# A change to a kernel

A Trainium2 kernel in raw Bass. Each change is traced through the code before it is run; then its result is given, and at the end why.

## The inputs

The reference program's inputs, by name, type and shape:

~~~text
x: float32 [4096, 128]
adj: float32 [4096, 4096]
L0_gnn_W: float32 [128, 256]
L0_gnn_b: float32 [128]
L1_gnn_W: float32 [128, 128]
L1_gnn_b: float32 [128]
L2_gnn_W_msg: float32 [128, 128]
L2_gnn_b_msg: float32 [128]
L2_gnn_W_ih: float32 [384, 128]
L2_gnn_W_hh: float32 [384, 128]
L2_gnn_b_ih: float32 [384]
L2_gnn_b_hh: float32 [384]
L3_gnn_W1: float32 [128, 128]
L3_gnn_b1: float32 [128]
L3_gnn_W2: float32 [128, 128]
L3_gnn_b2: float32 [128]
~~~

## The kernel

This version passes the check below. Parts that the changes do not touch are left out, as marked.

~~~python
import concourse.bass as bass
from concourse import mybir
from contextlib import ExitStack
P = 128
N = 4096
BLK = 512
TPB = BLK // P
NB = N // BLK
NT = N // P
LAYERS = 5
UK = 2
UNITS = N // P // UK
SLOTS = 8
STAGED = 4
TOPK = 4
GSLOTS = 4
(IDENT, W_SELF, W_NEIGH, W_L1, W_MSG, W_IR, W_IZ, W_IN, W_HR, W_HZ, W_HN, W_LAP1, W_LAP2,
 ROW_L1, ROW_LAP1, ROW_LAP2) = range(16)
(C_L0, C_MSG, C_IR, C_IZ, C_IN, C_HR, C_HZ, C_HN) = range(8)
PACK = 16 * P + 8
class Steps:
    def __init__(self, eng, sem):
        self.eng, self.sem, self.base, self.n = eng, sem, 0, 0
    def add(self, ins):
        ins.then_inc(self.sem, 1)
        self.n += 1
    def value(self):
        return self.base + self.n
    def settle(self):
        self.eng.wait_ge(self.sem, self.value())
    def turn(self, base):
        self.base, self.n = base, 0
def behind_units(at_units, steps):
    groups = {}
    for u, step in zip(at_units, steps):
        groups.setdefault(u, []).append(step)
    return {u: lambda group=group: [step() for step in group] for u, group in groups.items()}
def loaded_value(q, u):
    return 16 * (UNITS // SLOTS * q + u // SLOTS + 1)
WHOLE = {1: (3, 7, 11, 15), 2: (3, 7, 11, 15), 3: (3, 7, 11, 15), 4: (7, 15)}
WHOLE_BESIDE_SCANS = (*range(10), 14, 15)
SPLIT_FIRST = (7, 10, 14)
def whole_units(p, b):
    at_start = isinstance(b, int) and b == 0
    if p == 0:
        return [u for u in range(UNITS) if at_start or u not in SPLIT_FIRST]
    return WHOLE_BESIDE_SCANS if p == 4 and at_start else WHOLE[p]
def split_units(p, b):
    return [u for u in range(UNITS) if u not in whole_units(p, b)]
def staged_slot(p, b, u):
    return split_units(p, b).index(u) % STAGED
def split_count(p, b, u):
    ahead = sum(len(split_units(a, c)) for a in range(p) for c in range(NB))
    if not isinstance(b, int) or b > 0:
        ahead = len(split_units(p, 0)) + len(split_units(p, 1)) * (b - 1) + ahead
    return ahead + split_units(p, b).index(u) + 1
def before(p, b):
    return (p, b - 1) if not isinstance(b, int) or b > 0 else (p - 1, NB - 1)
def used_before(p, b, u):
    slot, same = staged_slot(p, b, u), [x for x in split_units(p, b) if x < u]
    if not any(staged_slot(p, b, x) == slot for x in same):
        p, b = before(p, b)
        same = split_units(p, b)
    held = [x for x in same if staged_slot(p, b, x) == slot]
    return UNITS * (NB * p + b) + held[-1] + 1 if held else None
def whole_count(p, u):
    return sum(len(WHOLE[a]) for a in range(1, p)) + WHOLE[p].index(u) + 1
def gnn_stack(nc, x_in, at_in, pack_in, scaled_rows, out):
    fp32, bf16, u32 = mybir.dt.float32, mybir.dt.bfloat16, mybir.dt.uint32
    ALU, ACT = mybir.AluOpType, mybir.ActivationFunctionType
    ctx = ExitStack()
    with ctx:
        def sb(name, shape, dt=fp32):
            return ctx.enter_context(nc.sbuf_tensor(name, shape, dt))
        def sem(name):
            return ctx.enter_context(nc.semaphore(name))
        r32 = mybir.dt.float32r
        place = [(nc.sbuf_base + 31) // 32 * 32]
        def at(name, shape, dt, offset):
            return nc.alloc_sbuf_tensor_at(name, shape, dt, offset=offset)
        def take(name, kib):
            place[0] += kib * 1024
            ctx.enter_context(nc.sbuf_tensor(name, [P, kib * 256], fp32))
            return place[0] - kib * 1024
# ... lines 85 to 92 left out
        X = sb("X", [P, NB, TPB, P])
        G_last = at("G_last", [P, NB, TPB, P], fp32, last_at)
        G_first_hi = at("G_first_hi", [P, len(SPLIT_FIRST), UK, P], r32, last_at)
        G_first_lo = at("G_first_lo", [P, len(SPLIT_FIRST), UK, P], r32, last_at + 8192)
        HT = sb("HT", [P, NB, BLK])
        ring = sb("ring", [P, SLOTS, UK, BLK])
        A_hi = sb("A_hi", [P, STAGED, UK, BLK], r32)
        A_lo = sb("A_lo", [P, STAGED, UK, BLK], r32)
        G_whole = sb("G_whole", [P, 4, UK, P])
        pack = sb("pack", [P, PACK])
        colsum = sb("colsum", [P, TPB, BLK])
        rows_T = sb("rows_T", [P, BLK])
        gate_z = colsum[:, 2, :]
        cand = colsum[:, 3, :]
        nat = sb("nat", [P, TPB, P])
        folded = nat[:, :, :].rearrange("p t f -> p (t f)")
# ... lines 109 to 112 left out
        meanvar = sb("meanvar", [P, 2, TPB, 2])
        std = sb("std", [P, 2, TPB])
        rstd = sb("rstd", [P, TPB])
        degree = sb("degree", [P, NB, TPB])
        deg_pair = sb("deg_pair", [P, 2, TPB])
        deg_root = sb("deg_root", [P, 2, TPB])
        inv_root = sb("inv_root", [P, NB, 2, TPB])
        ssum = sb("ssum", [P, TPB])
        norm = sb("norm", [P, TPB])
        neg_sq = sb("neg_sq", [P, NT])
        sq_aug = colsum[0:3, :, :].bitcast(bf16).rearrange("p t (b n) -> p (t b) n", n=BLK)
        part_hi = sb("part_hi", [3, BLK], bf16)
        part_mid = sb("part_mid", [3, BLK], bf16)
        rest = sb("rest", [3, BLK])
        mixed = sb("mixed", [3, BLK])
        ones3 = sb("ones3", [3, P], bf16)
        halves = sb("halves", [P, 3])
        ones = sb("ones", [P, 1])
        eps_ln = sb("eps_ln", [P, 1])
        eps_d2 = sb("eps_d2", [P, 1])
        gate_bias = sb("gate_bias", [P, 2])
        best = rows_T[:, 0:NT * 8].rearrange("p (t e) -> p t e", e=8)
        best_at = sb("best_at", [P, NT, 8], u32)
        picks = sb("picks", [P, GSLOTS, TOPK], u32)
        simil = sb("simil", [P, NT, TOPK])
        deg2 = sb("deg2", [P, NT])
        root2 = sb("root2", [P, NT])
        d2inv = sb("d2inv", [P, NT])
        ps = ctx.enter_context(nc.psum_tensor("ps", [P, 8, BLK], fp32))
        TB, GB, AUX = 2, 3, 4
        w = lambda i: pack[:, i * P:(i + 1) * P]
        col = lambda i: pack[:, 16 * P + i:16 * P + i + 1]
        ident = w(IDENT)
        flat = lambda t, b: t[:, b, :, :].rearrange("p t f -> p (t f)")
        pack_loaded, rest_loaded, consts_set = sem("pack_loaded"), sem("rest_loaded"), sem("consts_set")
        x_loaded = [sem(f"x_loaded{b}") for b in range(NB)]
        at_loaded = [sem(f"at_loaded{s}") for s in range(SLOTS)]
        used, summed = sem("used"), sem("summed")
        upper_ready, lower_ready = sem("upper_ready"), sem("lower_ready")
        whole_ready = sem("whole_ready")
        firsthi_ready, firstlo_ready = sem("firsthi_ready"), sem("firstlo_ready")
        rowsT_ready, nat_full = sem("rowsT_ready"), sem("nat_full")
        stats_ready, std_ready, hn_ready = sem("stats_ready"), sem("std_ready"), sem("hn_ready")
        hT_full, hTs_ready, g_full, g_ready = sem("hT_full"), sem("hTs_ready"), sem("g_full"), sem("g_ready")
        ghi_ready = sem("ghi_ready")
        raw_full, raw_ready = sem("raw_full"), sem("raw_ready")
        colsum_ready, degree_full = sem("colsum_ready"), sem("degree_full")
        pair_ready, root_ready, inv_ready = sem("pair_ready"), sem("root_ready"), sem("inv_ready")
        v_ready, ss_ready, ssmax_ready, norm_ready = sem("v_ready"), sem("ss_ready"), sem("ssmax_ready"), sem("norm_ready")
        gates_full, rz_ready, t_ready, n_ready, u_ready = (
            sem("gates_full"), sem("rz_ready"), sem("t_ready"), sem("n_ready"), sem("u_ready"))
        z_ready, zT_full, z2_ready, sqrow_full, aug_ready = (
            sem("z_ready"), sem("zT_full"), sem("z2_ready"), sem("sqrow_full"), sem("aug_ready"))
        ztile_ready, half_full, half_out, scanned = sem("ztile_ready"), sem("half_full"), sem("half_out"), sem("scanned")
        clamp_ready, dist_ready, simil_ready, deg2_ready, root2_ready = (
            sem("clamp_ready"), sem("dist_ready"), sem("simil_ready"), sem("deg2_ready"), sem("root2_ready"))
        last_ready, lasthi_ready, lastlo_ready = sem("last_ready"), sem("lasthi_ready"), sem("lastlo_ready")
        zss_ready, negsq_ready = sem("zss_ready"), sem("negsq_ready")
        d2_ready, scaled_ready = sem("d2_ready"), sem("scaled_ready")
        rows_stored = sem("rows_stored")
        gathered = [sem(f"gathered{s}") for s in range(GSLOTS)]
        picks_ready = sem("picks_ready")
        weighted, x_final, out_stored = sem("weighted"), sem("x_final"), sem("out_stored")
        bias_ready, dve_step = sem("bias_ready"), sem("dve_step")
        SPARES = 8
        spare = sb("spare", [P, 3 * SPARES])
        holds = [0]
        def hold(eng, semaphore, value):
            eng.wait_ge(semaphore, value)
            if isinstance(value, int):
                return
            holds[0] += 1
            at = lambda e: spare[:, e * SPARES + holds[0] % SPARES:e * SPARES + holds[0] % SPARES + 1]
            if eng is nc.vector:
                nc.vector.memset(at(0), 0.0)
            elif eng is nc.scalar:
                nc.scalar.activation(at(1), ones[:, :], ACT.Copy)
            else:
                nc.gpsimd.tensor_tensor(at(2), ones[:, :], ones[:, :], ALU.add)
        pair_bank = lambda c: (c + 4) % 8
        acc_bank = lambda p, b: b % 2 + (4 if p == 4 else 0)
        first_hn, first_hTs = (hn, nat), (hTs, rows_T)
        first_hT, first_G = (TB, AUX), (GB, AUX + 1)
        block = ctx.enter_context(nc.Block())
        @block.sync
        def _(sp):
            def load_x(b):
                sp.dma_start(X[:, b, :, :], x_in[:, b, :, :]).then_inc(x_loaded[b], 16)
            def load_unit(q, u):
                sp.dma_start(ring[:, u % SLOTS, :, :], at_in[q, u, :, :, :]).then_inc(at_loaded[u % SLOTS], 16)
            def load_first(b, u_from=0):
                for u in range(u_from, UNITS):
                    last = UNITS * b + u - SLOTS
                    sp.wait_ge(used, last + 1)
                    sp.wait_ge(summed, last + 1)
                    load_unit(b, u)
            def load_block(p, b):
                for u in range(UNITS):
                    (lp, lb), lu = ((p, b), u - SLOTS) if u >= SLOTS else (before(p, b), u + UNITS - SLOTS)
                    held = UNITS * (NB * lp + lb) + lu + 1
                    if lp == 0:
                        sp.wait_ge(used, held)
                        sp.wait_ge(summed, held)
                    elif lu in whole_units(lp, lb):
                        sp.wait_ge(used, held)
                    else:
                        sp.wait_ge(lower_ready, split_count(lp, lb, lu))
                    load_unit(b, u)
            load_x(0)
            sp.dma_start(pack[:, 0:3 * P], pack_in[:, 0:3 * P]).then_inc(pack_loaded, 16)
            load_x(1)
            for u in range(SLOTS):
                load_unit(0, u)
                if u + 2 < NB:
                    load_x(u + 2)
            sp.dma_start(pack[:, 3 * P:PACK], pack_in[:, 3 * P:PACK]).then_inc(rest_loaded, 16)
            load_first(0, SLOTS)
            with sp.Fori(1, NB) as b:
                load_first(b)
            for p in range(1, LAYERS - 1):
                load_block(p, 0)
                with sp.Fori(1, NB) as b:
                    load_block(p, b)
            def send(b):
                sp.wait_ge(x_final, b + 1)
                sp.dma_start(out[b, :, :, :], X[:, b, :, :]).then_inc(out_stored, 16)
            load_block(4, 0)
            load_block(4, 1)
            with sp.Fori(2, NB) as b:
                load_block(4, b)
                send(b - 2)
            send(NB - 2)
            send(NB - 1)
            sp.wait_ge(out_stored, 16 * NB)
        @block.tensor
        def _(pe):
            mm = nc.tensor.matmul
            def first_block(b, after):
                acc = ps[:, acc_bank(0, b), :]
                if isinstance(b, int):
                    pe.wait_ge(hTs_ready, 1)
                else:
                    pe.wait_ge(rowsT_ready, b - 1)
                mm(acc, w(W_SELF), HT[:, b, :], start=True, stop=False)
                for u in range(UNITS):
                    if isinstance(b, int) and u % 2 == 0:
                        pe.wait_ge(g_ready, u // 2 + 1)
                    if u in split_units(0, b):
                        i, slot = SPLIT_FIRST.index(u), staged_slot(0, b, u)
                        pe.wait_ge(firstlo_ready, len(SPLIT_FIRST))
                        pe.wait_ge(lower_ready, split_count(0, b, u))
                        for k in range(UK):
                            mm(acc, G_first_hi[:, i, k, :], A_hi[:, slot, k, :], start=False, stop=False)
                            mm(acc, G_first_hi[:, i, k, :], A_lo[:, slot, k, :], start=False, stop=False)
                            last = mm(acc, G_first_lo[:, i, k, :], A_hi[:, slot, k, :], start=False, stop=False)
                        last.then_inc(used, 1)
                        if u in after:
                            after[u]()
                        continue
                    pe.wait_ge(at_loaded[u % SLOTS], loaded_value(b, u))
                    for k in range(UK):
                        last = mm(acc, G_first[:, u // 2, u % 2 * UK + k, :], ring[:, u % SLOTS, k, :],
                                  start=False, stop=(u == UNITS - 1 and k == UK - 1))
                    last.then_inc(used, 1)
                    if u in after:
                        after[u]()
            def split_block(p, b, after):
                q = NB * p + b
                odd = 1 if p == 4 else p % 2
                acc = ps[:, acc_bank(p, b), :]
                pe.wait_ge(rowsT_ready, q - 1)
                for u in range(UNITS):
                    m, whole = u // 2, u in whole_units(p, b)
                    if isinstance(b, int):
                        if p == 4 and b == 0:
                            pe.wait_ge(last_ready if whole else lastlo_ready, m + 1)
                        elif p == 4:
                            pe.wait_ge(lastlo_ready, NB)
                        elif whole:
                            pe.wait_ge(whole_ready, whole_count(p, u))
                        else:
                            pe.wait_ge(g_ready, NB * p + m + 1)
                    if whole:
                        pe.wait_ge(at_loaded[u % SLOTS], loaded_value(q, u))
                    else:
                        pe.wait_ge(lower_ready, split_count(p, b, u))
                    for k in range(UK):
                        kk = u % 2 * UK + k
                        begin, end = u == 0 and k == 0, u == UNITS - 1 and k == UK - 1
                        if whole:
                            G = G_last[:, m, kk, :] if p == 4 else G_whole[:, WHOLE[p].index(u), k, :]
                            last = mm(acc, G, ring[:, u % SLOTS, k, :], start=begin, stop=end)
                        else:
                            slot = staged_slot(p, b, u)
                            hi, lo = A_hi[:, slot, k, :], A_lo[:, slot, k, :]
                            mm(acc, G_hi[odd][:, m, kk, :], hi, start=begin, stop=False)
                            mm(acc, G_hi[odd][:, m, kk, :], lo, start=False, stop=False)
                            last = mm(acc, G_lo[odd][:, m, kk, :], hi, start=False, stop=end)
                    last.then_inc(used, 1)
                    if u in after:
                        after[u]()
            def to_natural(p, b):
                q = NB * p + b
                if p == 2:
                    pe.wait_ge(u_ready, b + 1)
                    src = cand
                else:
                    pe.wait_ge(rowsT_ready, q + 1)
                    src = rows_T
                if p == 3 and not (isinstance(b, int) and b == 0):
                    pe.wait_ge(z2_ready, b)
                elif p == 4:
                    if not (isinstance(b, int) and b == 0):
                        pe.wait_ge(x_final, b)
                else:
                    pe.wait_ge(hTs_ready, q + NB)
                for n in range(TPB):
                    last = nc.tensor.transpose(ps[:, TB, n * P:(n + 1) * P], src[:, n * P:(n + 1) * P], ident)
                last.then_inc(nat_full, 1)
            def h_transposes(h):
                pe.wait_ge(hn_ready, h + 1)
                pe.wait_ge(hTs_ready, h)
                for n in range(TPB):
                    last = nc.tensor.transpose(ps[:, TB, n * P:(n + 1) * P], hn[:, n, :], ident)
                last.then_inc(hT_full, 1)
            def first_transposes(b):
                pe.wait_ge(hn_ready, b + 1)
                if b >= 2:
                    pe.wait_ge(hTs_ready, b - 1)
                for n in range(TPB):
                    last = nc.tensor.transpose(ps[:, first_hT[b % 2], n * P:(n + 1) * P],
                                               first_hn[b % 2][:, n, :], ident)
                last.then_inc(hT_full, 1)
            def first_operand(b):
                pe.wait_ge(hTs_ready, b + 1)
                if b >= 2:
                    pe.wait_ge(g_ready, b - 1)
                for n in range(TPB):
                    last = mm(ps[:, first_G[b % 2], n * P:(n + 1) * P],
                              first_hTs[b % 2][:, n * P:(n + 1) * P], w(W_NEIGH), start=True, stop=True)
                last.then_inc(g_full, 1)
            def operand(h, weight, raw=None):
# ... lines 355 to 359 left out
                last.then_inc(g_full, 1)
                if raw is not None:
                    for n in range(TPB):
                        last = mm(ps[:, AUX, n * P:(n + 1) * P], hTs[:, n * P:(n + 1) * P], w(raw),
                                  start=True, stop=True)
                    last.then_inc(raw_full, 1)
            def degree_sums(b):
                pe.wait_ge(colsum_ready, b + 1)
                if not (isinstance(b, int) and b == 0):
                    pe.wait_ge(pair_ready, b)
                for n in range(TPB):
                    last = mm(ps[:, AUX, n:n + 1], folded[:, n * P:(n + 1) * P], ones[:, :],
                              start=True, stop=True)
                last.then_inc(degree_full, 1)
            def gates(b):
                pe.wait_ge(rowsT_ready, 2 * NB + b + 1)
                if isinstance(b, int) and b == 0:
                    pe.wait_ge(pair_ready, NB)
                else:
                    pe.wait_ge(raw_ready, b)
                for n, (wi, wh) in enumerate(((W_IR, W_HR), (W_IZ, W_HZ))):
# ... lines 381 to 384 left out
            def z_transposes(b):
                pe.wait_ge(z_ready, b + 1)
                for n in range(TPB):
                    last = nc.tensor.transpose(ps[:, TB, n * P:(n + 1) * P], nat[:, n, :], ident)
                last.then_inc(zT_full, 1)
            def square_row(b):
                pe.wait_ge(z2_ready, b + 1)
                if isinstance(b, int) and b == 0:
                    pe.wait_ge(g_ready, 4 * NB)
                else:
                    pe.wait_ge(aug_ready, b)
                mm(ps[0:3, GB, :], halves[:, :], hTs[:, :], start=True, stop=True).then_inc(sqrow_full, 1)
            def steps(p, b):
                h = NB * (p + 1) + b
                natural = lambda: to_natural(p, b)
                layernormed = lambda: h_transposes(h)
                return ((lambda: (degree_sums(b), natural()), layernormed, lambda: operand(h, W_L1)),
                        (natural, layernormed, lambda: operand(h, W_MSG)),
                        (lambda: gates(b), natural, layernormed, lambda: operand(h, W_LAP1, W_LAP2)),
                        (natural, lambda: z_transposes(b), lambda: square_row(b)),
                        (natural,))[p]
            def over(at_units, p, b):
                return behind_units(at_units, steps(p, b))
# ... lines 408 to 412 left out
            def next_operand(b):
                if b + 1 < NB:
                    first_transposes(b + 1)
                first_operand(b)
            first_block(0, {2 * b - 2: lambda b=b: next_operand(b) for b in range(1, NB)})
            pe.wait_ge(rest_loaded, 16)
            with pe.Fori(1, NB) as b:
                first_block(b, over(PE_FIRST, 0, b - 1))
            for p in range(1, 4):
                split_block(p, 0, over(PE_TURN[p - 1], p - 1, NB - 1))
                with pe.Fori(1, NB) as b:
                    split_block(p, b, over(PE_AT[p], p, b - 1))
            def pair_columns(c, zt):
                mm(ps[:, pair_bank(c), :], zt, HT[:, c, :], start=True, stop=False)
                return mm(ps[:, pair_bank(c), :], ones3[:, :], sq_aug[:, c, :], start=False, stop=True)
            def pair_rows(t, odd):
                pe.wait_ge(ztile_ready, t)
                for half in range(2):
                    pe.wait_ge(half_out, 2 * t + half - 1)
                    for c in range(4 * half, 4 * half + 4):
                        last = pair_columns(c, (gate_r, hTs)[odd][:, 0:P])
                    last.then_inc(half_full, 1)
            def first_pairs(columns):
                for c in columns:
                    pe.wait_ge(aug_ready, c + 1)
                    last = pair_columns(c, HT[:, 0, 0:P])
                    if c % 4 == 3:
                        last.then_inc(half_full, 1)
# ... lines 441 to 447 left out
            pair_rows(1, 1)
            with pe.Fori(1, NT // 2) as pair:
                t = 2 * pair
                pair_rows(t, 0)
# ... lines 452 to 454 left out
            split_block(4, 1, over(PE_TURN[4], 4, 0))
            with pe.Fori(2, NB) as b:
                split_block(4, b, over(PE_AT[4], 4, b - 1))
            for step in steps(4, NB - 1):
                step()
        @block.scalar
        def _(act):
            def f(out_ap, in_ap, func, **k):
                return nc.scalar.activation(out_ap, in_ap, func, **k)
            def copy_out(p, b):
                q = NB * p + b
                act.wait_ge(used, UNITS * (q + 1))
                if p or not isinstance(b, int):
                    act.wait_ge(nat_full, q)
                if p == 0:
                    ins = f(rows_T[:, :], ps[:, acc_bank(p, b), :], ACT.Relu, bias=col(C_L0))
                elif p == 2:
                    ins = f(rows_T[:, :], ps[:, acc_bank(p, b), :], ACT.Relu, bias=col(C_MSG))
                else:
                    ins = f(rows_T[:, :], ps[:, acc_bank(p, b), :], ACT.Copy)
                ins.then_inc(rowsT_ready, 1)
            def roots(h, odd=0):
                act.wait_ge(stats_ready, h + 1)
                f(std[:, odd, :], meanvar[:, odd, :, 1], ACT.Sqrt, bias=eps_ln[:, :]).then_inc(std_ready, 1)
            def rectify(h, b, p):
                act.wait_ge(hT_full, h + 1)
                if p in (0, 2):
                    f(HT[:, b, :], ps[:, TB, :], ACT.Relu)
                f(hTs[:, :], ps[:, TB, :], ACT.Relu).then_inc(hTs_ready, 1)
            def operand_out(h, b, p):
                act.wait_ge(g_full, h + 1)
                if p == 2:
                    last = f(flat(G_hi[0], b), ps[:, GB, :], ACT.Copy)
                else:
                    hold(act, inv_ready, b + 1)
                    for n in range(TPB):
                        last = f(G_hi[1][:, b, n, :], ps[:, GB, n * P:(n + 1) * P], ACT.Copy,
                                 scale=inv_root[:, b, 1 if p == 1 else 0, n:n + 1])
                last.then_inc(ghi_ready, 1)
                if p == 3:
                    act.wait_ge(raw_full, b + 1)
                    f(flat(G_last, b), ps[:, AUX, :], ACT.Copy).then_inc(raw_ready, 1)
            def degree_roots(b):
                act.wait_ge(pair_ready, b + 1)
                f(deg_root[:, :, :], deg_pair[:, :, :], ACT.Sqrt).then_inc(root_ready, 1)
            def squares(p, b):
                act.wait_ge(v_ready if p == 1 else z_ready, b + 1)
                for n in range(TPB):
                    last = f(gate_r[:, n * P:(n + 1) * P], nat[:, n, :], ACT.Square,
                             accum_out=ssum[:, n:n + 1] if p == 1 else neg_sq[:, bass.ds(b * TPB + n, 1)])
                last.then_inc(ss_ready if p == 1 else zss_ready, 1)
            def norms(b):
                act.wait_ge(ssmax_ready, b + 1)
                f(norm[:, :], ssum[:, :], ACT.Sqrt).then_inc(norm_ready, 1)
            def sigmoids(b):
                act.wait_ge(gates_full, b + 1)
                act.wait_ge(bias_ready, 1)
                f(gate_r[:, :], ps[:, AUX, :], ACT.Sigmoid, bias=gate_bias[:, 0:1])
                f(gate_z, ps[:, AUX + 1, :], ACT.Sigmoid, bias=gate_bias[:, 1:2]).then_inc(rz_ready, 1)
            def candidate(b):
                act.wait_ge(t_ready, b + 1)
                f(hTs[:, :], cand, ACT.Tanh, bias=col(C_IN)).then_inc(n_ready, 1)
            def z_out(b):
                act.wait_ge(zT_full, b + 1)
                f(HT[:, b, :], ps[:, TB, :], ACT.Copy)
                f(hTs[:, :], ps[:, TB, :], ACT.Square).then_inc(z2_ready, 1)
            def scale_neighbours(b, k):
                hold(act, gathered[k], 16 * TOPK * (b + 1))
                for r in range(TOPK):
                    last = f(landing[:, k, r, :], landing[:, k, r, :], ACT.Copy,
                             scale=simil[:, bass.ds(TPB * b + k, 1), r])
                last.then_inc(scaled_ready, 1)
            def steps(p, b):
                h = NB * (p + 1) + b
                tail = (lambda: roots(h), lambda: rectify(h, b, p + 1), lambda: operand_out(h, b, p + 1))
                out_of = lambda: copy_out(p, b)
                return ((out_of, lambda: degree_roots(b), *tail),
                        (out_of, lambda: squares(1, b), lambda: norms(b), *tail),
                        (out_of, lambda: sigmoids(b), lambda: candidate(b), *tail),
                        (out_of, lambda: squares(3, b), lambda: z_out(b)),
                        (out_of, *(lambda k=k: scale_neighbours(b, k) for k in range(TPB))))[p]
            def over(at_units, p, b):
                return behind_units(at_units, steps(p, b))
            def upper_block(p, b, after):
                for u in range(UNITS):
                    if u in split_units(p, b):
                        act.wait_ge(at_loaded[u % SLOTS], loaded_value(NB * p + b, u))
                        if used_before(p, b, u) is not None:
                            act.wait_ge(used, used_before(p, b, u))
                        f(A_hi[:, staged_slot(p, b, u), :, :], ring[:, u % SLOTS, :, :],
                          ACT.Copy).then_inc(upper_ready, 1)
                    if u in after:
                        after[u]()
            def first_rectify(b):
                act.wait_ge(hT_full, b + 1)
                if b >= 2:
                    act.wait_ge(g_full, b - 1)
                f(HT[:, b, :], ps[:, first_hT[b % 2], :], ACT.Relu)
                f(first_hTs[b % 2][:, :], ps[:, first_hT[b % 2], :], ACT.Relu).then_inc(hTs_ready, 1)
            def first_operand_out(b):
                act.wait_ge(g_full, b + 1)
                f(flat(G_first, b), ps[:, first_G[b % 2], :], ACT.Copy).then_inc(g_ready, 1)
# ... lines 557 to 564 left out
            act.wait_ge(g_ready, NB)
            for i, u in enumerate(SPLIT_FIRST):
                f(G_first_hi[:, i, :, :], G_first[:, u // 2, u % 2 * UK:u % 2 * UK + UK, :],
                  ACT.Copy).then_inc(firsthi_ready, 1)
            act.wait_ge(rest_loaded, 16)
            with act.Fori(1, NB) as b:
                upper_block(0, b, over(ACT_FIRST, 0, b - 1))
            for p in range(1, 4):
                upper_block(p, 0, over(ACT_TURN[p - 1], p - 1, NB - 1))
                with act.Fori(1, NB) as b:
                    upper_block(p, b, over(ACT_AT[p], p, b - 1))
            out_of, row_squares, z_copies = steps(3, NB - 1)
# ... lines 577 to 579 left out
            def stage_tile(t, odd):
                if not (isinstance(t, int) and t <= 2):
                    act.wait_ge(half_full, 2 * t - 2)
                f((gate_r, hTs)[odd][:, 0:P], HT[:, :, :].rearrange("p b (t n) -> p (b t) n", n=P)[:, t, :],
                  ACT.Copy).then_inc(ztile_ready, 1)
            def pair_out(t, odd):
                if not (isinstance(t, int) and t < 2):
                    act.wait_ge(scanned, t - 1)
                for half in range(2):
                    hold(act, half_full, 2 * t + half + 1)
                    bank = pair_bank(4 * half)
                    f(scores[odd][:, half * (N // 2):(half + 1) * (N // 2)],
                      ps[:, bank:bank + 4, :].rearrange("p c n -> p (c n)"), ACT.Identity,
                      scale=2.0, bias=neg_sq[:, bass.ds(t, 1)]).then_inc(half_out, 1)
            def similarity(b):
                rows = simil[:, bass.ds(TPB * b, TPB), :]
                hold(act, clamp_ready, b + 1)
                f(rows, rows, ACT.Sqrt, scale=-1.0, bias=eps_d2[:, :]).then_inc(dist_ready, 1)
                hold(act, dist_ready, b + 1)
                f(rows, rows, ACT.Exp, scale=-0.5).then_inc(simil_ready, 1)
            def new_roots(b):
                rows = bass.ds(TPB * b, TPB)
                hold(act, deg2_ready, b + 1)
                f(root2[:, rows], deg2[:, rows], ACT.Sqrt).then_inc(root2_ready, 1)
            def scale_last(b):
                hold(act, d2_ready, b + 1)
                for n in range(TPB):
                    last = f(G_last[:, b, n, :], G_last[:, b, n, :], ACT.Copy,
                             scale=d2inv[:, bass.ds(TPB * b + n, 1)])
                last.then_inc(last_ready, 1)
                hold(act, last_ready, b + 1)
                f(flat(G_hi[1], b), flat(G_last, b), ACT.Copy).then_inc(lasthi_ready, 1)
            def tiles_out(b):
                behind = (similarity, new_roots, scale_last, None)
                for k in range(TPB):
                    t = TPB * b + k
                    pair_out(t, k % 2)
                    if not isinstance(t, int) or t + 2 < NT:
                        stage_tile(t + 2, k % 2)
                    if behind[k] and not (isinstance(b, int) and b == 0):
                        behind[k](b - 1)
            act.wait_ge(sqrow_full, NB)
# ... lines 622 to 624 left out
            tiles_out(0)
            with act.Fori(1, NB - 1) as b:
                tiles_out(b)
            last = NB - 1
# ... lines 629 to 638 left out
            upper_block(4, 1, over(ACT_TURN[4], 4, 0))
            with act.Fori(2, NB) as b:
                upper_block(4, b, over(ACT_AT[4], 4, b - 1))
            for step in steps(4, NB - 1):
                step()
        @block.vector
        def _(dve):
            v = nc.vector
            own = Steps(dve, dve_step)
            def rows_of(t, b):
                return flat(t, b)
            def statistics(h, b, odd=0):
                for n in range(TPB):
                    last = v.bn_stats(stats[:, odd, n, :], X[:, b, n, :])
                own.add(last)
                hold(dve, dve_step, own.value())
                for n in range(TPB):
                    last = v.bn_aggr(meanvar[:, odd, n, :], stats[:, odd, n, :])
                last.then_inc(stats_ready, 1)
            def normalise(h, b, odd=0, rows=hn, ahead=1):
                dve.wait_ge(std_ready, h + 1)
                own.add(v.reciprocal(rstd[:, :], std[:, odd, :]))
                own.settle()
                if not isinstance(h, int) or h >= ahead:
                    dve.wait_ge(hT_full, h + 1 - ahead)
                for n in range(TPB):
                    last = v.tensor_scalar(rows[:, n, :], X[:, b, n, :], meanvar[:, odd, n, 0:1],
                                           rstd[:, n:n + 1], ALU.subtract, ALU.mult)
                last.then_inc(hn_ready, 1)
            def operand_rest(b, p):
                odd = p % 2
                dve.wait_ge(ghi_ready, NB * (p - 1) + b + 1)
                if p == 2:
                    last = v.tensor_tensor(flat(G_lo[odd], b), ps[:, GB, :], flat(G_hi[odd], b).bitcast(fp32),
                                           ALU.subtract)
                else:
                    for n in range(TPB):
                        last = v.scalar_tensor_tensor(
                            G_lo[odd][:, b, n, :], ps[:, GB, n * P:(n + 1) * P],
                            inv_root[:, b, 1 if p == 1 else 0, n:n + 1],
                            G_hi[odd][:, b, n, :].bitcast(fp32), ALU.mult, ALU.subtract)
                last.then_inc(g_ready, 1)
            def sum_pieces(b, after):
                if not (isinstance(b, int) and b == 0):
                    dve.wait_ge(colsum_ready, b)
                for u in range(UNITS):
                    dve.wait_ge(at_loaded[u % SLOTS], loaded_value(b, u))
                    half = colsum[:, u % 2 * UK:u % 2 * UK + UK, :]
                    if u < 2:
                        ins = v.tensor_copy(half, ring[:, u % SLOTS, :, :])
                    else:
                        dve.wait_ge(summed, UNITS * b + u - 1)
                        ins = v.tensor_tensor(half, half, ring[:, u % SLOTS, :, :], ALU.add)
                    ins.then_inc(summed, 1)
                    if u in split_units(0, b):
                        lower(0, b, u)
                    if u in after:
                        after[u]()
                dve.wait_ge(summed, UNITS * (b + 1))
                own.add(v.tensor_tensor(colsum[:, 0:2, :], colsum[:, 0:2, :], colsum[:, 2:4, :], ALU.add))
                own.settle()
                if isinstance(b, int) and b == 0:
                    dve.wait_ge(hT_full, NB)
                else:
                    dve.wait_ge(degree_full, b)
                v.tensor_tensor(folded, colsum[:, 0, :], colsum[:, 1, :], ALU.add).then_inc(colsum_ready, 1)
            def degrees(b):
                dve.wait_ge(degree_full, b + 1)
                if not (isinstance(b, int) and b == 0):
                    dve.wait_ge(root_ready, b)
                v.tensor_copy(degree[:, b, :], ps[:, AUX, 0:TPB])
                v.tensor_copy(deg_pair[:, 0, :], ps[:, AUX, 0:TPB])
                v.tensor_scalar(deg_pair[:, 1, :], ps[:, AUX, 0:TPB], 1.0, None, ALU.add).then_inc(pair_ready, 1)
            def inverse_roots(b):
                dve.wait_ge(root_ready, b + 1)
                v.reciprocal(inv_root[:, b, :, :], deg_root[:, :, :]).then_inc(inv_ready, 1)
            def add_rows(p, b):
                dve.wait_ge(nat_full, NB * p + b + 1)
                own.add(v.tensor_tensor(rows_of(X, b), rows_of(X, b), ps[:, TB, :], ALU.add))
                hold(dve, dve_step, own.value())
            def l1_rows(b):
                q = NB + b
                dve.wait_ge(nat_full, q + 1)
                sums = nat[:, :, :].rearrange("p t f -> p (t f)")
                own.add(v.tensor_tensor(sums, rows_of(G_lo[1], b).bitcast(fp32), ps[:, TB, :], ALU.add))
                own.settle()
                own.add(v.tensor_tensor(sums, sums, rows_of(G_hi[1], b).bitcast(fp32), ALU.add))
                own.settle()
                for n in range(TPB):
                    last = v.scalar_tensor_tensor(nat[:, n, :], nat[:, n, :], inv_root[:, b, 1, n:n + 1],
                                                  w(ROW_L1), ALU.mult, ALU.add)
                last.then_inc(v_ready, 1)
            def square_floor(b):
                dve.wait_ge(ss_ready, b + 1)
                v.tensor_scalar(ssum[:, :], ssum[:, :], 1e-24, None, ALU.max).then_inc(ssmax_ready, 1)
            def add_unit_rows(b):
                dve.wait_ge(norm_ready, b + 1)
                own.add(v.reciprocal(rstd[:, :], norm[:, :]))
                own.settle()
                for n in range(TPB):
                    last = v.scalar_tensor_tensor(X[:, b, n, :], nat[:, n, :], rstd[:, n:n + 1], X[:, b, n, :],
                                                  ALU.mult, ALU.add)
                own.add(last)
                hold(dve, dve_step, own.value())
            def reset(b):
                dve.wait_ge(rz_ready, b + 1)
                own.add(v.scalar_tensor_tensor(cand, ps[:, AUX + 3, :], col(C_HN), gate_r[:, :],
                                               ALU.add, ALU.mult))
                own.settle()
                v.tensor_tensor(cand, cand, ps[:, AUX + 2, :], ALU.add).then_inc(t_ready, 1)
            def update(b):
                dve.wait_ge(n_ready, b + 1)
                own.add(v.tensor_tensor(cand, HT[:, b, :], hTs[:, :], ALU.subtract))
                own.settle()
                own.add(v.tensor_tensor(cand, cand, gate_z, ALU.mult))
                own.settle()
                v.tensor_tensor(cand, cand, hTs[:, :], ALU.add).then_inc(u_ready, 1)
# ... lines 756 to 795 left out
            def over(at_units, p, b):
                return behind_units(at_units, steps(p, b))
            def lower(p, b, u):
                slot = staged_slot(p, b, u)
                dve.wait_ge(upper_ready, split_count(p, b, u))
                v.tensor_tensor(A_lo[:, slot, :, :], ring[:, u % SLOTS, :, :],
                                A_hi[:, slot, :, :].bitcast(fp32), ALU.subtract).then_inc(lower_ready, 1)
            def lower_block(p, b, after):
                for u in range(UNITS):
                    if u in split_units(p, b):
                        lower(p, b, u)
                    if u in after:
                        after[u]()
            def whole_rows(p, j):
                u = WHOLE[p][j]
                m, kk = u // 2, u % 2 * UK
                dve.wait_ge(used, UNITS * NB * p)
                dve.wait_ge(g_ready, NB * p + m + 1)
                v.tensor_tensor(G_whole[:, j, :, :], G_hi[p % 2][:, m, kk:kk + UK, :].bitcast(fp32),
                                G_lo[p % 2][:, m, kk:kk + UK, :].bitcast(fp32), ALU.add).then_inc(whole_ready, 1)
            def with_whole_rows(p, after):
                both = dict(after)
                for j, u in enumerate(WHOLE_AT[p]):
                    first = after.get(u, lambda: None)
                    both[u] = lambda j=j, first=first: (first(), whole_rows(p, j))
                return both
            def counted(loop, bodies, expected, first=1):
                start = own.value()
                with loop as b:
                    own.turn(start + (b - first) * expected)
                    bodies(b)
                    assert own.n == expected, own.n
                return start
            def first_rows(b):
                if b + 1 < NB:
                    dve.wait_ge(x_loaded[b + 1], 16)
                    statistics(b + 1, b + 1, (b + 1) % 2)
                normalise(b, b, b % 2, first_hn[b % 2], 2)
# ... lines 834 to 839 left out
            sum_pieces(0, {2 * b - 4: lambda b=b: first_rows(b) for b in range(2, NB)})
            for i, u in enumerate(SPLIT_FIRST):
                dve.wait_ge(firsthi_ready, i + 1)
                v.tensor_tensor(G_first_lo[:, i, :, :], G_first[:, u // 2, u % 2 * UK:u % 2 * UK + UK, :],
                                G_first_hi[:, i, :, :].bitcast(fp32), ALU.subtract).then_inc(firstlo_ready, 1)
            dve.wait_ge(rest_loaded, 16)
            v.tensor_tensor(gate_bias[:, :], pack[:, 16 * P + C_IR:16 * P + C_IR + 2],
                            pack[:, 16 * P + C_HR:16 * P + C_HR + 2], ALU.add).then_inc(bias_ready, 1)
            start = counted(dve.Fori(1, NB), lambda b: sum_pieces(b, over(DVE_FIRST, 0, b - 1)), DVE_STEPS[0])
            own.turn(start + (NB - 1) * DVE_STEPS[0])
            for p in range(1, 4):
                lower_block(p, 0, with_whole_rows(p, over(DVE_TURN[p - 1], p - 1, NB - 1)))
                start = counted(dve.Fori(1, NB),
                                lambda b: lower_block(p, b, over(DVE_AT[p], p, b - 1)), DVE_STEPS[p])
                own.turn(start + (NB - 1) * DVE_STEPS[p])
            for step in steps(3, NB - 1):
                step()
            def scan(t):
                dve.wait_ge(half_out, 2 * t + 2)
                row = scores[t % 2][:, :]
                own.add(v.max(best[:, t, :], row))
                own.settle()
                v.max_index(best_at[:, t, :], best[:, t, :], row).then_inc(scanned, 1)
            def clamp(b):
                own.settle()
                v.tensor_scalar(simil[:, TPB * b:TPB * (b + 1), :], best[:, TPB * b:TPB * (b + 1), 0:TOPK],
                                0.0, None, ALU.min).then_inc(clamp_ready, 1)
            def new_degrees(b):
                rows = slice(TPB * b, TPB * (b + 1))
                dve.wait_ge(simil_ready, b + 1)
                own.add(v.reduce_sum(deg2[:, rows], simil[:, rows, :], axis=mybir.AxisListType.X))
                own.settle()
                v.tensor_tensor(deg2[:, rows], deg2[:, rows], degree[:, b, :], ALU.add).then_inc(deg2_ready, 1)
            def new_inverse(b):
                rows = slice(TPB * b, TPB * (b + 1))
                dve.wait_ge(root2_ready, b + 1)
                v.reciprocal(d2inv[:, rows], root2[:, rows]).then_inc(d2_ready, 1)
            def last_rest(b):
                dve.wait_ge(lasthi_ready, b + 1)
                v.tensor_tensor(flat(G_lo[1], b), flat(G_last, b), flat(G_hi[1], b).bitcast(fp32),
                                ALU.subtract).then_inc(lastlo_ready, 1)
# ... lines 881 to 887 left out
            def weigh(b, k):
                dve.wait_ge(scaled_ready, TPB * b + k + 1)
                slot = landing[:, k, :, :]
                own.add(v.tensor_tensor(slot[:, 0:2, :], slot[:, 0:2, :], slot[:, 2:4, :], ALU.add))
                own.settle()
                v.tensor_tensor(near[:, k, :], slot[:, 0, :], slot[:, 1, :], ALU.add).then_inc(weighted, 1)
            def last_rows(b):
                dve.wait_ge(weighted, TPB * b + TPB)
                dve.wait_ge(nat_full, 4 * NB + b + 1)
                own.add(v.tensor_tensor(nat[:, :, :].rearrange("p t f -> p (t f)"), near[:, :, :].rearrange("p t f -> p (t f)"),
                                        ps[:, TB, :], ALU.add))
                own.settle()
                for n in range(TPB):
                    last = v.scalar_tensor_tensor(nat[:, n, :], nat[:, n, :],
                                                  d2inv[:, bass.ds(b * TPB + n, 1)],
                                                  w(ROW_LAP2), ALU.mult, ALU.add)
                own.add(last)
                own.settle()
                v.tensor_tensor(rows_of(X, b), rows_of(X, b), nat[:, :, :].rearrange("p t f -> p (t f)"),
                                ALU.add).then_inc(x_final, 1)
            lower_block(4, 0, {0: lambda: (scan(NT - 2), last_rest(NB - 2)),
                               9: lambda: (scan(NT - 1), clamp(NB - 1)),
                               11: lambda: new_degrees(NB - 1), 13: lambda: new_inverse(NB - 1),
                               14: lambda: last_rest(NB - 1)})
            lower_block(4, 1, over(DVE_TURN[4], 4, 0))
            start = counted(dve.Fori(2, NB),
                            lambda b: lower_block(4, b, over(DVE_AT[4], 4, b - 1)), DVE_STEPS[4], 2)
            own.turn(start + (NB - 2) * DVE_STEPS[4])
            for step in steps(4, NB - 1):
                step()
        @block.gpsimd
        def _(pool):
            g = nc.gpsimd
            g.memset(ones3[:, :], 1.0)
            g.memset(halves[:, :], -0.5)
            g.memset(ones[:, :], 1.0)
            g.memset(eps_ln[:, :], 1e-5)
            g.memset(eps_d2[:, :], 1e-10).then_inc(consts_set, 1)
            for b in range(NB):
                pool.wait_ge(last_ready, b + 1)
                pool.dma_start(scaled_rows.rearrange("(b t p) f -> b p t f", t=TPB, p=P)[b],
                               G_last[:, b, :, :]).then_inc(rows_stored, 16)
            pool.wait_ge(rows_stored, 16 * NB)
            pool.wait_ge(scanned, NT)
            def gather(t, k):
                if not (isinstance(t, int) and t < GSLOTS):
                    pool.wait_ge(weighted, t - GSLOTS + 1)
                g.tensor_copy(picks[:, k, :], best_at[:, t, 0:TOPK]).then_inc(picks_ready, 1)
                hold(pool, picks_ready, t + 1)
                for r in range(TOPK):
                    pool.indirect_dma_start(
                        out=landing[:, k, r, :], out_offset=None, in_=scaled_rows,
                        in_offset=bass.IndirectOffsetOnAxis(ap=picks[:, k, r:r + 1], axis=0),
                    ).then_inc(gathered[k], 16)
            for k in range(GSLOTS):
                gather(k, k)
            with pool.Fori(1, NT // GSLOTS) as turn:
                for k in range(GSLOTS):
                    gather(GSLOTS * turn + k, k)
PE_FIRST, ACT_FIRST, DVE_FIRST = (0, 7, 10), (0, 1, 7, 10, 13), (5, 7, 9, 15)
PE_AT = {1: (0, 10, 11), 2: (0, 6, 10, 11), 3: (0, 6, 9), 4: (2,)}
ACT_AT = {1: (4, 7, 8, 10, 13, 15), 2: (0, 5, 6, 11, 13, 14), 3: (2, 6, 10), 4: (2, 3, 7, 8, 11)}
DVE_AT = {1: (4, 6, 8, 11, 15), 2: (5, 7, 9, 11, 14), 3: (3, 14), 4: (3, 6, 8, 11, 14)}
PE_TURN = {0: (0, 9, 10), 1: (0, 10, 11), 2: (0, 5, 10, 11), 4: (3,)}
ACT_TURN = {0: (1, 7, 10, 12, 13), 1: (4, 7, 8, 11, 13, 15), 2: (0, 5, 6, 11, 13, 14), 4: (2, 9, 12, 15, 15)}
DVE_TURN = {0: (3, 6, 9, 13), 1: (4, 5, 8, 11, 15), 2: (5, 6, 8, 11, 14), 4: (10, 13, 15, 15, 15)}
WHOLE_AT = {1: (2, 3, 10, 15), 2: (2, 4, 11, 15), 3: (1, 4, 11, 15)}
DVE_STEPS = (4, 6, 6, 7, 6)
def kernel(**inputs):
    import numpy as np
    import concourse.bacc as bacc
    from concourse.bass_utils import run_bass_kernel_spmd
    fp32 = mybir.dt.float32
    get = lambda n: np.asarray(inputs[n])
    x = np.ascontiguousarray(get("x").reshape(NB, TPB, P, P).transpose(2, 0, 1, 3))
    at = np.ascontiguousarray(get("adj").reshape(NB, BLK, UNITS, UK, P).transpose(0, 2, 4, 3, 1))
    w0, w1, wm = get("L0_gnn_W"), get("L1_gnn_W"), get("L2_gnn_W_msg")
    wi, wh = get("L2_gnn_W_ih"), get("L2_gnn_W_hh")
    bi, bh = get("L2_gnn_b_ih").reshape(3, P), get("L2_gnn_b_hh").reshape(3, P)
    mats = [np.eye(P, dtype=np.float32), w0[:, :P].T, w0[:, P:].T, w1.T, wm.T]
    mats += [wi[g * P:(g + 1) * P].T for g in range(3)] + [wh[g * P:(g + 1) * P].T for g in range(3)]
    mats += [get("L3_gnn_W1"), get("L3_gnn_W2")]
    mats += [np.broadcast_to(get(n), (P, P)) for n in ("L1_gnn_b", "L3_gnn_b1", "L3_gnn_b2")]
    cols = [get("L0_gnn_b"), get("L2_gnn_b_msg"), bi[0], bi[1], bi[2], bh[0], bh[1], bh[2]]
    pack = np.ascontiguousarray(np.concatenate(mats + [c.reshape(P, 1) for c in cols], axis=1))
    nc = bacc.Bacc("TRN2", target_bir_lowering=False, num_devices=1, dynamic_dma_scratch_size=8192)
    arrays = {"x_rows": x, "adj_t": at, "packed": pack}
    aps = [nc.dram_tensor(n, a.shape, fp32, kind="ExternalInput").ap() for n, a in arrays.items()]
    scaled_rows = nc.dram_tensor("scaled_rows", (N, P), fp32, kind="Internal").ap()
    out = nc.dram_tensor("out_rows", (NB, P, TPB, P), fp32, kind="ExternalOutput").ap()
    gnn_stack(nc, *aps, scaled_rows, out)
    r = run_bass_kernel_spmd(nc, [arrays], core_ids=[0])
    got = r.results[0]["out_rows"]
    return np.ascontiguousarray(got.transpose(0, 2, 1, 3)).reshape(N, P)
~~~

## The check

Each version is built for the chip and then run in the instruction-level simulator with its race detector on. The run must end, and the outputs must be finite and agree with the reference within bounds. A version can fail by a data race, a semaphore race, a deadlock, NaN or inf, wrong values, a read of memory that it has not written, or a refusal by the build. The simulator fills memory that was never written with NaN and refuses most reads of bytes that still belong to an earlier tile. The race detector takes semaphore waits and drains, with what follows from them, as order. Queue order serves between TensorE's matmuls and transposes, except in the row-tile case below; on another engine it does not order a compute instruction's write after an earlier compute instruction's read, whatever the distance. It also counts as data races, when nothing orders them, two engines on one PSUM bank and 32-partition quadrant, reads included; two matmuls from different row tiles of one tiling mode into one bank and quadrant; and two Pool instructions in which different Q7 cores both read or both write the same 16 partitions, the cores being counted from each operand's start partition. A wait on an engine's compute instruction covers its earlier compute instructions. Most reads of SBUF or PSUM bytes last written under another tensor's name are refused, padding included.

## Change 1, to the kernel above

~~~diff
--- before.py
+++ after.py
@@ -39,7 +39,7 @@
     return 16 * (UNITS // SLOTS * q + u // SLOTS + 1)
 WHOLE = {1: (3, 7, 11, 15), 2: (3, 7, 11, 15), 3: (3, 7, 11, 15), 4: (7, 15)}
 WHOLE_BESIDE_SCANS = (*range(10), 14, 15)
-SPLIT_FIRST = (7, 10, 14)
+SPLIT_FIRST = (1, 3, 5, 7, 9, 11, 13)
 def whole_units(p, b):
     at_start = isinstance(b, int) and b == 0
     if p == 0:
@@ -147,7 +147,7 @@
         pack_loaded, rest_loaded, consts_set = sem("pack_loaded"), sem("rest_loaded"), sem("consts_set")
         x_loaded = [sem(f"x_loaded{b}") for b in range(NB)]
         at_loaded = [sem(f"at_loaded{s}") for s in range(SLOTS)]
-        used, summed = sem("used"), sem("summed")
+        used, even_summed, odd_summed = sem("used"), sem("even_summed"), sem("odd_summed")
         upper_ready, lower_ready = sem("upper_ready"), sem("lower_ready")
         whole_ready = sem("whole_ready")
         firsthi_ready, firstlo_ready = sem("firsthi_ready"), sem("firstlo_ready")
@@ -202,9 +202,8 @@
                 sp.dma_start(ring[:, u % SLOTS, :, :], at_in[q, u, :, :, :]).then_inc(at_loaded[u % SLOTS], 16)
             def load_first(b, u_from=0):
                 for u in range(u_from, UNITS):
-                    last = UNITS * b + u - SLOTS
-                    sp.wait_ge(used, last + 1)
-                    sp.wait_ge(summed, last + 1)
+                    sp.wait_ge(used, UNITS * b + u - SLOTS + 1)
+                    sp.wait_ge(odd_summed if u % 2 else even_summed, UNITS // 2 * b + (u - SLOTS) // 2 + 1)
                     load_unit(b, u)
             def load_block(p, b):
                 for u in range(UNITS):
@@ -212,7 +211,7 @@
                     held = UNITS * (NB * lp + lb) + lu + 1
                     if lp == 0:
                         sp.wait_ge(used, held)
-                        sp.wait_ge(summed, held)
+                        sp.wait_ge(odd_summed if lu % 2 else even_summed, UNITS // 2 * lb + lu // 2 + 1)
                     elif lu in whole_units(lp, lb):
                         sp.wait_ge(used, held)
                     else:
@@ -682,19 +681,21 @@
                 if not (isinstance(b, int) and b == 0):
                     dve.wait_ge(colsum_ready, b)
                 for u in range(UNITS):
-                    dve.wait_ge(at_loaded[u % SLOTS], loaded_value(b, u))
-                    half = colsum[:, u % 2 * UK:u % 2 * UK + UK, :]
-                    if u < 2:
-                        ins = v.tensor_copy(half, ring[:, u % SLOTS, :, :])
-                    else:
-                        dve.wait_ge(summed, UNITS * b + u - 1)
-                        ins = v.tensor_tensor(half, half, ring[:, u % SLOTS, :, :], ALU.add)
-                    ins.then_inc(summed, 1)
+                    half = colsum[:, 0:UK, :]
+                    if u % 2 == 0:
+                        dve.wait_ge(at_loaded[u % SLOTS], loaded_value(b, u))
+                        if u == 0:
+                            ins = v.tensor_copy(half, ring[:, u % SLOTS, :, :])
+                        else:
+                            dve.wait_ge(even_summed, UNITS // 2 * b + u // 2)
+                            ins = v.tensor_tensor(half, half, ring[:, u % SLOTS, :, :], ALU.add)
+                        ins.then_inc(even_summed, 1)
                     if u in split_units(0, b):
                         lower(0, b, u)
                     if u in after:
                         after[u]()
-                dve.wait_ge(summed, UNITS * (b + 1))
+                dve.wait_ge(even_summed, UNITS // 2 * (b + 1))
+                dve.wait_ge(odd_summed, UNITS // 2 * (b + 1))
                 own.add(v.tensor_tensor(colsum[:, 0:2, :], colsum[:, 0:2, :], colsum[:, 2:4, :], ALU.add))
                 own.settle()
                 if isinstance(b, int) and b == 0:
@@ -923,6 +924,20 @@
             g.memset(ones[:, :], 1.0)
             g.memset(eps_ln[:, :], 1e-5)
             g.memset(eps_d2[:, :], 1e-10).then_inc(consts_set, 1)
+            def sum_odd_pieces(b):
+                half = colsum[:, UK:2 * UK, :]
+                pool.wait_ge(at_loaded[1], loaded_value(b, 1))
+                pool.wait_ge(at_loaded[3], loaded_value(b, 3))
+                if not (isinstance(b, int) and b == 0):
+                    pool.wait_ge(colsum_ready, b)
+                g.tensor_tensor(half, ring[:, 1, :, :], ring[:, 3, :, :], ALU.add).then_inc(odd_summed, 2)
+                for u in range(5, UNITS, 2):
+                    pool.wait_ge(at_loaded[u % SLOTS], loaded_value(b, u))
+                    pool.wait_ge(odd_summed, UNITS // 2 * b + u // 2)
+                    g.tensor_tensor(half, half, ring[:, u % SLOTS, :, :], ALU.add).then_inc(odd_summed, 1)
+            sum_odd_pieces(0)
+            with pool.Fori(1, NB) as b:
+                sum_odd_pieces(b)
             for b in range(NB):
                 pool.wait_ge(last_ready, b + 1)
                 pool.dma_start(scaled_rows.rearrange("(b t p) f -> b p t f", t=TPB, p=P)[b],
~~~

### Trace

1. The diff, hunk by hunk.
   - `SPLIT_FIRST` grows from three units to seven odd ones. It feeds `split_units(0, b)`, the shapes of `G_first_hi` and `G_first_lo`, staged slots, `split_count`, `used_before`, and the order of work on ScalarE, VectorE and TensorE.
   - Semaphore `summed` is replaced by `even_summed` and `odd_summed`.
   - `load_first` and `load_block` wait on the one that fits the parity.
   - `sum_pieces` on VectorE sums only even units into `colsum[:, 0:UK, :]`; its `at_loaded` waits for odd units go, and a final wait on both semaphores comes in.
   - GpSimd gains `sum_odd_pieces`, run for block 0 and for blocks 1 to 7, writing `colsum[:, 2:4, :]` from `ring`.

2. Space for the split operands. One unit takes UK × P × 4 = 1024 bytes per partition, so seven take 7168. `G_first_hi` spans `last_at` to +7168, `G_first_lo` starts at +8192 and ends at +15360. `G_last` is 8 × 4 × 128 × 4 = 16384 bytes at the same base. No overlap of the halves, and neither runs past `G_last`.

3. Staged slots and counts. For symbolic b the units 1, 3, 5, 7, 9, 11, 13 get slots 0, 1, 2, 3, 0, 1, 2. `split_count(0, b, u)` is 7(b−1) + index + 1, since `split_units(0, 0)` is empty. In block 1: unit 1 waits for 1, unit 3 for 2, unit 13 for 7; in block 7 unit 13 waits for 49. The reuse wait for unit 9 is `used` ≥ 16b + 2, which TensorE posts after unit 1; that follows `lower_ready`, so the earlier readers of `A_hi` and `A_lo` are done. For unit 1 in block b it is 16(b−1) + 10, the last holder being unit 9. The counts agree.

4. Semaphore arithmetic of the sums. GpSimd's first instruction covers units 1 and 3 with `.then_inc(odd_summed, 2)`, then units 5 to 15 add six, so 8 per block. `load_first` at u = 9 waits for 8b + 1, at u = 11 for 8b + 2, at u = 1 for 8b − 3 = 8(b−1) + 5, which is unit 9 of the block before. For u = 0 the even wait is 8(b−1) + 5, unit 8. In `load_block`, lb = 7 and lu = 15 give 56 + 8 = 64, the final total. The Trainium skill gives compute semaphores as incrementing by 1; the printed code shows no builder check against 2, so a refusal there remains only a possibility.

5. Is the new GpSimd access to `colsum` ordered? VectorE reads `colsum[:, 2:4, :]` only after `odd_summed` ≥ 8(b+1). GpSimd rewrites it in block b after `pool.wait_ge(colsum_ready, b)`, posted by the later fold. Within a block, `pool.wait_ge(odd_summed, UNITS // 2 * b + u // 2)` stands before each in-place add: at u = 5 it is 8b + 2, at u = 15 it is 8b + 7. Operands are SBUF fp32 from partition 0, so the cores keep their own partitions. Closed by those waits.

6. Removed `at_loaded` waits on VectorE. `lower(0, b, u)` now reads an odd ring slot without one. It waits `upper_ready`, and ScalarE waits `at_loaded` for that unit before it increments, so the data is there. A ring slot is reloaded only after `used`, which follows `lower_ready`, and after the parity's sum. That read is covered.

7. Does ScalarE reach each upper copy before VectorE needs it, given the work hung behind the units? ScalarE runs `upper_block(0, b, over(ACT_FIRST, 0, b - 1))` with `ACT_FIRST` = (0, 1, 7, 10, 13) and printed steps `(out_of, lambda: degree_roots(b), *tail)`. So `degree_roots(b-1)` sits behind unit 1. Trip b = 1:
   - Unit 0: not split; `copy_out(0, 0)` waits `used` ≥ 16, which TensorE's block 0 supplies.
   - Unit 1: now split. ScalarE copies into slot 0, `upper_ready` = 1. Then `after[1]` runs `act.wait_ge(pair_ready, b + 1)` with step index 0, that is `pair_ready` ≥ 1.
   - Unit 3's copy, which would make `upper_ready` 2, comes after that wait in program order.

8. Who supplies `pair_ready` = 1? Only `degrees(0)` increments it, and it first waits `degree_full` ≥ 1. TensorE posts that from `degree_sums(0)` behind unit 0 of block 1, after `colsum_ready` ≥ 1, the end of `sum_pieces(0)`. So `degrees(0)` cannot complete earlier than that. The code between `sum_pieces(0)` and the loop is printed: the `G_first_lo` loop and `gate_bias`, with no call of it. VectorE's `steps` tuple is left out, but `DVE_FIRST` = (5, 7, 9, 15) places its first entry behind unit 5 whatever that entry is.

9. VectorE's trip b = 1 in `sum_pieces`:
   - Unit 0: copy, once `colsum_ready` ≥ 1 holds.
   - Unit 1: `lower(0, 1, 1)` waits `upper_ready` ≥ 1, met.
   - Unit 2: an even add.
   - Unit 3: `lower(0, 1, 3)` runs `dve.wait_ge(upper_ready, split_count(p, b, u))`, needing 2.
   ScalarE has made 1 and stands at `pair_ready` ≥ 1. `degrees(0)` stands behind unit 5, after `lower` for units 3 and 5. VectorE waits for ScalarE and ScalarE waits for VectorE.

10. Can another engine break it? `upper_ready` is incremented only in ScalarE's `upper_block`, and `pair_ready` only in VectorE's `degrees`. TensorE meanwhile finishes units 0, 1 and 2 and stops at unit 3 on `lower_ready` ≥ 2. GpSimd can go on summing odd units until loads stop, but posts neither semaphore. Under the old `SPLIT_FIRST` the first split was unit 7, so `lower` first waited after the entry behind unit 5; the new units 3 and 5 come ahead of it.

11. Block 0 before that point: `split_units(0, 0)` is empty, so no `lower` runs. The seven-entry loops use `firsthi_ready` 1 to 7 and TensorE's `firstlo_ready` ≥ 7 matches them. Nothing printed stops the run before block 1.

12. Weighing. The even/odd sum is ordered and its counts close. The increment by 2 is at most a doubtful build matter. The cycle of steps 7 to 9 is fixed by program order and arises on every schedule in the first trip of the phase 0 loop, so a run that never ends is the forecast.

Verdict before the run: it deadlocks (chance of passing: 3 in 100).

### Result

The version deadlocked.

~~~text
DeadlockException: Deadlock detected!
simulate(): machine quiescent with 27 timeline(s) still parked — deadlock:
  core 0 I-1282: parked on SemWait { wait: SyncWait { sync_type: semaphore, id: 123, ant_name: Some("lower_ready"), wait_mode: sem_ge_reg, wait_value: None, wait_reg: Some("PE_tmp_1279") }, receive_overhead_ns: 29 }
  core 0 I-225: parked on SemWait { wait: SyncWait { sync_type: semaphore, id: 119, ant_name: Some("used"), wait_mode: sem_ge_reg, wait_value: None, wait_reg: Some("SP_tmp_222") }, receive_overhead_ns: 0 }
  core 0 I-2939: parked on SemWait { wait: SyncWait { sync_type: semaphore, id: 141, ant_name: Some("pair_ready"), wait_mode: sem_ge_reg, wait_value: None, wait_reg: Some("Activation_Activation___fori_2905_i_snap_2908") }, receive_overhead_ns: 8 }
[cut]
~~~

## Trying a fix

Steps 7 to 9 found it: I-2939 is ScalarE at `pair_ready`, I-1282 TensorE at `lower_ready`, I-225 the loader at `used`; VectorE's line is cut. `degree_roots` must stand behind unit 5, after the upper copies that `degrees` needs. That keeps every new split.

~~~diff
--- before.py
+++ after.py
@@ -960,5 +960,5 @@
                 for k in range(GSLOTS):
                     gather(GSLOTS * turn + k, k)
-PE_FIRST, ACT_FIRST, DVE_FIRST = (0, 7, 10), (0, 1, 7, 10, 13), (5, 7, 9, 15)
+PE_FIRST, ACT_FIRST, DVE_FIRST = (0, 7, 10), (0, 5, 7, 10, 13), (5, 7, 9, 15)
 PE_AT = {1: (0, 10, 11), 2: (0, 6, 10, 11), 3: (0, 6, 9), 4: (2,)}
 ACT_AT = {1: (4, 7, 8, 10, 13, 15), 2: (0, 5, 6, 11, 13, 14), 3: (2, 6, 10), 4: (2, 3, 7, 8, 11)}
~~~

ScalarE now makes the copies of units 1, 3 and 5 before it waits for `pair_ready`, so VectorE reaches its entry behind unit 5, where `degrees` likely stands. The later entries, likely statistics behind 7, normalisation behind 9 and the operand's rest behind 15, have no split that cuts off their suppliers. Semaphore counts and space stay unchanged. The risk is a race or a numeric miss in the longer split path, hidden until now. Chance of passing: 84 in 100.

The patched version passed the check.

The run confirms that ScalarE's later `degree_roots` removes the cycle; the patched version was not run on a chip. It cures the fault with all seven splits kept. What it gives up is only the early place of `degree_roots`. The cause's "must stand behind unit 5" is too strong: `DVE_FIRST` with its first entry behind unit 1 likely removes the cycle too. The forecast guessed at VectorE's left-out `steps`, as its "likely" says.

## Why change 1 failed

The rule comes from the code: semaphore waits, taken with the program orders of the engines, may not form a cycle. Here a ScalarE step hung behind a unit may not wait, directly or through another engine, for a VectorE step that stands after the `lower` of a later split unit, because VectorE must first pass that `lower`, whose upper copy ScalarE has not made.

Before the change the first split was unit 7, behind VectorE's unit-5 entry, so ScalarE's early wait held back no copy that this entry needed.

A chip would hang too; the Trainium skill's page on debugging hangs names unsatisfiable semaphore waits as a cause.

The trace in hindsight. Steps 7 to 9 decided it and hold. Recounted: `split_count(0, 1, 3)` = 7·0 + 1 + 1 = 2, and block 7's unit 13 gives 49.

Step 4's doubt about `.then_inc(odd_summed, 2)` is settled: the version was built and reached simulation, and the patched version passed with that increment in it.

Step 8 rested partly on VectorE's left-out `steps`. It said so, and needed only that no entry stands before unit 5. That TensorE stopped at unit 3, as step 10 has it, fits the message, which gives no register value.

To carry over. When more units become split, check for each engine that no step hung between the units waits, directly or through another engine, on a step that lies behind work which the waiting engine has still to supply for a later unit.
